# A change to a kernel

A Trainium2 kernel in raw Bass. Each change is traced through the code before it is run; then its result is given, and at the end why.

## The inputs

From the reference program:

~~~python
kernel_name = 'mk_seq_postln_d1_jaxref_r4_426656'
_drawn_inputs = setup_inputs
def setup_inputs(seed: int=0):
    np.random.seed(seed)
    _w = jnp.asarray
    def _L0_attn_setup():
        import jax, jax.numpy as jnp
        import numpy as np
        from jax import lax
        H = 16
        MB = 16
        LR = 1.0
        ROPE_BASE = 10000.0
        LN_EPS = 1e-05
        def _rotate_half(u):
            u1, u2 = jnp.split(u, 2, axis=-1)
            return jnp.concatenate([-u2, u1], axis=-1)
        key = jax.random.key(seed)
        ks = jax.random.split(key, 4)
        B, S, D = (4, 1024, 512)
        x = jax.random.normal(ks[0], (B, S, D), dtype=jnp.float32)
        scale = 1.0 / np.sqrt(D)
        Wk = jax.random.normal(ks[1], (D, D), dtype=jnp.float32) * scale
        Wv = jax.random.normal(ks[2], (D, D), dtype=jnp.float32) * scale
        Wo = jax.random.normal(ks[3], (D, D), dtype=jnp.float32) * scale
        ln_gamma = jnp.ones((D,), dtype=jnp.float32)
        ln_beta = jnp.zeros((D,), dtype=jnp.float32)
        return {'x': x, 'Wk': Wk, 'Wv': Wv, 'Wo': Wo, 'ln_gamma': ln_gamma, 'ln_beta': ln_beta}
    _L0_attn_in = _L0_attn_setup()
    def _L0_ffn_setup():
        import jax, jax.numpy as jnp
        import numpy as np
        H = 512
        E = 8
        TOPK = 2
        I_MOE = 256
        I_SH = 1024
        def _silu_and_mul(gu):
            g, u = jnp.split(gu, 2, axis=-1)
            return jax.nn.silu(g) * u
        key = jax.random.key(seed)
        ks = jax.random.split(key, 6)
        s = lambda *sh: 1.0 / np.sqrt(sh[-2])
        hidden_states = jax.random.normal(ks[0], (2, 256, H), dtype=jnp.float32)
        w_gate = jax.random.normal(ks[1], (H, E), dtype=jnp.float32) * (1.0 / np.sqrt(H))
        w_gate_up = jax.random.normal(ks[2], (E, H, 2 * I_MOE), dtype=jnp.float32) * (1.0 / np.sqrt(H))
        w_down = jax.random.normal(ks[3], (E, I_MOE, H), dtype=jnp.float32) * (1.0 / np.sqrt(I_MOE))
        w_sh_gate_up = jax.random.normal(ks[4], (H, 2 * I_SH), dtype=jnp.float32) * (1.0 / np.sqrt(H))
        w_sh_down = jax.random.normal(ks[5], (I_SH, H), dtype=jnp.float32) * (1.0 / np.sqrt(I_SH))
        return {'hidden_states': hidden_states, 'w_gate': w_gate, 'w_gate_up': w_gate_up, 'w_down': w_down, 'w_sh_gate_up': w_sh_gate_up, 'w_sh_down': w_sh_down}
    _L0_ffn_in = _L0_ffn_setup()
    _d = {'L0_attn_x': _L0_attn_in['x'], 'L0_attn_Wk': _L0_attn_in['Wk'], 'L0_attn_Wv': _L0_attn_in['Wv'], 'L0_attn_Wo': _L0_attn_in['Wo'], 'L0_attn_ln_gamma': _L0_attn_in['ln_gamma'], 'L0_attn_ln_beta': _L0_attn_in['ln_beta'], 'L0_ffn_w_gate': _L0_ffn_in['w_gate'], 'L0_ffn_w_gate_up': _L0_ffn_in['w_gate_up'], 'L0_ffn_w_down': _L0_ffn_in['w_down'], 'L0_ffn_w_sh_gate_up': _L0_ffn_in['w_sh_gate_up'], 'L0_ffn_w_sh_down': _L0_ffn_in['w_sh_down']}
    _x0 = _d['L0_attn_x']
    _d['L0_attn_x'] = jax.random.normal(jax.random.fold_in(jax.random.key(seed), 1), (4, 512, 512), dtype=_x0.dtype)
    del _x0
    return _d
def setup_inputs(seed=0):
    import zlib
    import numpy as np
    out = dict(_drawn_inputs(seed))
    spreads = {'L0_attn_ln_gamma': (1.0, 0.2), 'L0_attn_ln_beta': (0.0, 0.1)}
    factors = {}
    for name, (base, spread) in spreads.items():
        noise = np.random.default_rng([zlib.crc32(name.encode()), seed]).standard_normal(out[name].shape)
        drawn = base * np.exp(spread * noise) if base else spread * noise
        out[name] = jnp.asarray(drawn.astype(out[name].dtype))
    for name, factor in factors.items():
        out[name] = (out[name] * factor).astype(out[name].dtype)
    return out
~~~

## The kernel

This version passes the check below. Parts that the changes do not touch are left out, as marked.

~~~python
from contextlib import ExitStack
import numpy as np
import concourse.bass as bass
from concourse import mybir
F32 = mybir.dt.float32
F32R = mybir.dt.float32r
ALU = mybir.AluOpType
ACT = mybir.ActivationFunctionType
AX = mybir.AxisListType.X
# ... lines 10 to 15 stand in the diff
    def __init__(self, sem):
        self.sem, self.count, self.items, self.seen = sem, 0, [], {}
    def wait(self, *tokens):
        for t in tokens:
            if t is None:
                continue
            sem, value = t
            if self.seen.get(id(sem), 0) < value:
                self.seen[id(sem)] = value
                self.items.append(("w", sem, value))
    def op(self, fn, *tokens, inc=True):
        self.wait(*tokens)
        self.items.append(("i", fn, self.sem if inc else None, 1))
        if inc:
            self.count += 1
            return (self.sem, self.count)
        return None
    def dma(self, out, in_, stream, *tokens):
        self.wait(*tokens)
        stream.count += 16
        self.items.append(("i", lambda e: e.dma_start(out, in_), stream.sem, 16))
        return (stream.sem, stream.count)
    def play(self, eng):
        for it in self.items:
# ... lines 40 to 45 left out
class Stream:
    def __init__(self, sem):
        self.sem, self.count = sem, 0
def program(nc, xT, xtok, wkT, wvT, woT, gam, bet, wg, wgu, wd, wsgu, wsd, cosd, sind, maskd, negid, identd, lowd, constd, upd, out):
    ctx = ExitStack()
    with ctx:
        def sem(name):
            return ctx.enter_context(nc.semaphore(name))
        def sb(stack, name, shape, dt=F32):
            return stack.enter_context(nc.sbuf_tensor(name, [128] + shape, dt))
        PE, DV, AC, PO, SP = (Queue(sem(n)) for n in ("s_pe", "s_dve", "s_act", "s_pool", "s_sp"))
        bank = [ctx.enter_context(nc.psum_tensor(f"bank{i}", [128, 512], F32)) for i in range(8)]
        x1 = sb(ctx, "x1", [NT, 512])
        ident = sb(ctx, "ident", [128])
        RAW = sb(ctx, "RAW", [2, 4096])
        GH = sb(ctx, "GH", [2, 4, 512], F32R)
        GL = sb(ctx, "GL", [2, 4, 512], F32R)
# ... lines 63 to 65 left out
        comb = sb(ctx, "comb", [NT, 8])
# ... lines 67 to 70 left out
        mv = sb(ctx, "mv", [4, 2])
        rstd = sb(ctx, "rstd", [4, 2])
        d_const = Stream(sem("d_const"))
        t_ident = SP.dma(ident[:], identd, d_const)
# ... lines 75 to 81 stand in the diff
        loaded, gdone_, ddone_, gused, dused = {}, {}, {}, {}, {}
        eid_tok = [None]
        graw = RAW[:, :, 0:2048].rearrange("p a (k n) -> p a k n", k=4)
        draw = RAW[:, :, 2048:3072].rearrange("p a (k n) -> p a k n", k=2)
        DH = xh[:].rearrange("p (a k) n -> p a k n", a=2)
# ... lines 87 to 99 stand in the diff
                loaded[w] = SP.dma(draw[:, p, :, :], chunked(wsd[n * 256:n * 256 + 256, :]), d_raw[p])
            else:
                SP.wait(eid_tok[0])
                s = d_raw[p]
                s.count += 32
                def both(e):
                    v = e.value_load(eid[0:1, n:n + 1], min_val=0, max_val=7)
                    e.dma_start(graw[:, p, :, :], wgu[bass.ds(v, 1), :, :].rearrange("a (k p) n -> p (a k) n", p=128)).then_inc(s.sem, 16)
# ... lines 108 to 125 stand in the diff
            a = AC.op(lambda e: e.activation(hi, src, ACT.Copy), *tokens, *free)
# ... lines 127 to 162 stand in the diff
        d_wvk = [Stream(sem(f"d_wv{k}")) for k in range(4)]
        d_xt = [Stream(sem("d_xt0")), Stream(sem("d_xt1"))]
        stage = KK[:, 1, :, :]
# ... lines 166 to 180 left out
        for k in range(4):
            ws[0, k] = split(WH[:, 0, k, :], WL[:, 0, k, :], stage[:, 0, 512 * k:512 * k + 512], t_wk[k])
            xs[0, k] = split(xh[:, k, :], xl[:, k, :], xr[:, k, :], t_x[k])
# ... lines 184 to 190 stand in the diff
        t_bias, t_wos = [None], []
        def wo_bias():
            for k in range(4):
                t = PE.op(lambda e, k=k: e.matmul(bank[6][:], betr[:, k, :], wor[:, k, :], start=(k == 0), stop=(k == 3)),
                          tbk, t_wo, inc=(k == 3))
# ... lines 196 to 198 left out
        t_wog = [None]
# ... lines 200 to 204 left out
        free = {i: () for i in range(8)}
        scan_done = {}
        def project(q, u):
            j, hg, par = u % 2, u // 2, q % 2
# ... lines 209 to 220 left out
            if j == 0:
# ... lines 222 to 233 left out
                def rest2(s2):
                    s3 = DV.op(lambda e: e.tensor_tensor(kT, shuf[:], t1[:], ALU.add), s2, p, t_stage_free, *gone)
                    s4 = DV.op(lambda e: e.transpose(kst, kT), s3, *gone)
# ... lines 237 to 243 stand in the diff
                    ready[q].append(s)
            return rest
        kfree = []
# ... lines 247 to 253 left out
        rtok = [None, None]
# ... lines 255 to 260 left out
        def scan_z(n, h):
            q, par = n // 8, (n // 8) % 2
            last = None
            for pp in range(4):
                hg, bp = 2 * h + pp // 2, pp % 2
                for g in range(4):
                    c0 = hg * 512 + (n % 8) * 64 + bp * 32
                    last = PE.op(lambda e, g=g, c0=c0, pp=pp: e.matmul(
                        bank[h][32 * g:32 * g + 32, pp * 64:pp * 64 + 64], KK[32 * g:32 * g + 32, par, 0, c0:c0 + 32],
                        W[h][32 * g:32 * g + 32, pp * 64:pp * 64 + 64], start=True, stop=True),
                        wtok[h], rtok[h], *(ready[q] if n % 8 == 0 else ()), inc=(pp == 3 and g == 3))
            ztok[h] = last
        def scan_r(n, h):
# ... lines 274 to 280 stand in the diff
            r3 = rr.rearrange("p (a c) -> p a c", a=4)
            rtok[h] = DV.op(lambda e: e.tensor_tensor(r3, r3, mb, ALU.mult), s, t_c2)
            rdone[n, h] = rtok[h]
        rdone = {}
        def scan_g(n, h):
            par, i = (n // 8) % 2, n // 2
            for pp in range(4):
                hg, bp = 2 * h + pp // 2, pp % 2
                for g in range(4):
                    c0 = hg * 512 + (n % 8) * 64 + bp * 32
                    last = PE.op(lambda e, g=g, c0=c0, pp=pp: e.matmul(
# ... lines 292 to 298 left out
        gdone = {}
        state = {}
        mvfree = {}
        def norm_stats(src, tok, slot):
            a = DV.op(lambda e: e.bn_stats(st[:, slot, :], src), tok, mvfree.get(slot))
            b = DV.op(lambda e: e.bn_aggr(mv[:, slot, :], st[:, slot, :]), a)
            c = PO.op(lambda e: e.tensor_scalar(rstd[:, slot, 0:1], mv[:, slot, 1:2], EPS, None, ALU.add), b)
            return PO.op(lambda e: e.tensor_tensor(rstd[:, slot, 1:2], rstd[:, slot, 0:1], mhalf[:], ALU.pow), c, t_mh)
        def out_rows(i):
            par = (i // 4) % 2
            rd = (rdone[2 * i, 0], rdone[2 * i, 1], rdone[2 * i + 1, 0], rdone[2 * i + 1, 1])
# ... lines 310 to 316 stand in the diff
                    zo, zz.rearrange("p (g b) e -> p g b e", g=4), vv.rearrange("p (g b) e -> p g b e", g=4), ALU.add),
                    a, state.get("zT"))
            zst_done[i] = b
# ... lines 320 to 322 left out
        def zt(i):
            state["zT"] = DV.op(lambda e: e.transpose(zT[:], zst[:].rearrange("p a b c d -> p (a b c d)")), state["zst"], state.get("T1"))
        def t_one(i):
            b = 6
            for g in range(4):
                t = PE.op(lambda e, g=g: e.transpose(bank[b][:, g * 128:g * 128 + 128], zT[:, g * 128:g * 128 + 128], ident[:]),
                          state["zT"], *free[b], inc=(g == 3))
            state["T1"] = t
        def stats_one(i):
# ... lines 332 to 338 stand in the diff
            for g in range(4):
                t = PE.op(lambda e, g=g: e.transpose(bank[b][:, g * 128:g * 128 + 128], xn[:, g * 128:g * 128 + 128], ident[:]),
                          state["xn"], *free[b], inc=(g == 3))
            state["T2"] = t
            hi, src = oh[:].rearrange("p a b -> p (a b)"), bank[b][:]
            state["oh"] = AC.op(lambda e: e.activation(hi, src, ACT.Copy), t, state.get("WO"))
        def lo_two(i):
# ... lines 346 to 354 stand in the diff
            for k in range(4):
                for aa, ww in ((oh, OH), (oh, OL), (ol, OH)):
                    n += 1
                    t = PE.op(lambda e, k=k, aa=aa, ww=ww, n=n: e.matmul(bank[b][:], aa[:, k, :], ww[:, k, :], start=(n == 1), stop=(n == 12)),
# ... lines 359 to 373 stand in the diff
                t = PE.op(lambda e, g=g: e.transpose(bank[b][:, g * 128:g * 128 + 128], x1[:, i, g * 128:g * 128 + 128], ident[:]),
                          x1done[i], *free[b], inc=(g == 3))
            a = AC.op(lambda e: e.activation(x1f[:].rearrange("p a b -> p (a b)"), bank[b][:], ACT.Copy), t, state.get("R"))
            free[b] = (a,)
            state["x1f"] = a
        def router(i):
            b = 6
            for k in range(4):
                t = PE.op(lambda e, k=k: e.matmul(bank[b][:, 0:8], x1f[:, k, :], wgs[:, k, :], start=(k == 0), stop=(k == 3)),
                          state["x1f"], t_c2, *free[b], inc=(k == 3))
# ... lines 384 to 390 stand in the diff
        later = []
        def split_x(q, k, tok):
            a = AC.op(lambda e: e.activation(xh[:, k, :], xr[:, k, :], ACT.Copy), tok, last_unit[0])
            b = DV.op(lambda e: e.tensor_tensor(xl[:, k, :], xr[:, k, :], xh[:, k, :].bitcast(F32), ALU.subtract), a, tok, last_unit[0])
            xs[q, k] = (a, b)
        def slot(n):
# ... lines 397 to 402 left out
            if q + 1 < NB:
                if loc in (0, 1):
                    if loc == 0:
                        last_unit[0] = (PE.sem, PE.count)
# ... lines 407 to 413 left out
            if q + 1 < NB and loc in UNIT_SLOTS:
                later.append(project(q + 1, UNIT_SLOTS.index(loc)))
            if n == 0:
# ... lines 417 to 431 stand in the diff
                    for h in (0, 1):
                        scan_z(step, h)
                        scan_r(step, h)
                else:
# ... lines 436 to 485 stand in the diff
        def routing():
# ... lines 487 to 493 stand in the diff
            other = pr[:].unsqueeze(2).to_broadcast([128, NT, 8, 8])
# ... lines 495 to 528 stand in the diff
                                                cst[:, 0:8].unsqueeze(1).to_broadcast([128, 8, 8]), ALU.is_gt), cc, t_c3)
            c = DV.op(lambda e: e.tensor_reduce(ce[:, 0, :], v[:, 0:64].rearrange("p (a b) -> p a b", a=8), AX, ALU.add), c)
            cur, nxt = 0, 1
# ... lines 532 to 536 left out
            v2 = v[:, 64:64 + 8 * RT].rearrange("p (a b) -> p a b", b=8)
            x = DV.op(lambda e: e.tensor_tensor(v2, ce[:, up, :].unsqueeze(1).to_broadcast([128, RT, 8]),
                                                cst[:, 8:8 + RT].unsqueeze(2).to_broadcast([128, RT, 8]), ALU.is_le), c)
# ... lines 540 to 553 stand in the diff
                a = DV.op(lambda e, j=j: e.tensor_reduce(red[:, j, :], pr[:], AX, ALU.add), a)
                a = DV.op(lambda e, j=j: e.tensor_copy(SI[:, j, :], red[:, j, :]), a)
# ... lines 556 to 574 stand in the diff
            for j in range(2):
                gather(j)
# ... lines 577 to 671 stand in the diff
        rdone_, ydone = {}, {}
        def turn_r(j):
            p = j % 2
            toks = []
# ... lines 676 to 709 left out
        def down_r(j):
# ... lines 711 to 713 left out
            for h in range(2):
# ... lines 715 to 726 left out
                s = j * 256 + h * 128
                yfree[yslot] = SP.dma(yd[s:s + 128, :], yv, d_yy[yslot], a)
            lastdown[p] = t
# ... lines 730 to 737 stand in the diff
                load(j + 6)
                if j + 1 < RT:
# ... lines 740 to 749 left out
        t_y = tuple((s.sem, s.count) for s in d_yy)
        ytok = {}
        def fetch(i):
            p = i % 2
            PO.wait(wtoks["SI"], yfree2[p], *t_y)
            s = d_ya[p]
            for j in range(2):
                s.count += 16
                PO.items.append(("i", lambda e, j=j: e.indirect_dma_start(
                    xg[:, p, j, :], None, yd, bass.IndirectOffsetOnAxis(ap=SI[:, j, i:i + 1], axis=0)), s.sem, 16))
            ytok[i] = (s.sem, s.count)
        def join(i):
            p = i % 2
# ... lines 763 to 769 stand in the diff
                fetch(i + 2)
        def finish(tiles):
            ts = [norm_stats(x1[:, i, :], acc_tok[i], i % 4) for i in tiles]
            for i, t in zip(tiles, ts):
# ... lines 774 to 776 left out
                last = SP.dma(out[i * 128:i * 128 + 128, :], x1[:, i, :], d_out, f)
# ... lines 778 to 782 left out
        seq = [(base + n, q) for n in range(4) for q in (2, 3)]
# ... lines 784 to 804 left out
        SP.wait(last_out)
# ... lines 806 to 823 left out
    fr = (np.arange(512, dtype=np.float32)[:, None] * inv[None, :]).astype(np.float32)
# ... lines 825 to 829 left out
    mask = ((rows[:, None] % 32) // 16 == np.arange(64)[None, :] // 32).astype(np.float32)
# ... lines 831 to 837 left out
def kernel(**inputs):
# ... lines 839 to 856 left out
    for name, a in arrays:
        a = np.ascontiguousarray(a)
        given[f"in_{name}"] = a
        args.append(nc.dram_tensor(f"in_{name}", a.shape, mybir.dt.from_np(a.dtype), kind="ExternalInput").ap())
    args.append(nc.dram_tensor("out_x", (2048, 512), F32, kind="ExternalOutput").ap())
# ... lines 862 to 864 left out
~~~

## The check

Each version is built for the chip and then run in the instruction-level simulator with its race detector on. The run must end, and the outputs must be finite and agree with the reference within bounds. A version can fail by a data race, a semaphore race, a deadlock, NaN or inf, wrong values, a read of memory that it has not written, or a refusal by the build. The simulator fills memory that was never written with NaN and refuses most reads of bytes that still belong to an earlier tile. The race detector takes semaphore waits and drains, with what follows from them, as order. Queue order serves between TensorE's matmuls and transposes, except in the row-tile case below; on another engine it does not order a compute instruction's write after an earlier compute instruction's read, whatever the distance. It also counts as data races, when nothing orders them, two engines on one PSUM bank and 32-partition quadrant, reads included; two matmuls from different row tiles of one tiling mode into one bank and quadrant; and two Pool instructions in which different Q7 cores both read or both write the same 16 partitions, the cores being counted from each operand's start partition. A wait on an engine's compute instruction covers its earlier compute instructions. Most reads of SBUF or PSUM bytes last written under another tensor's name are refused, padding included.

## Change 1, to the kernel above

~~~diff
--- before.py
+++ after.py
@@ -10,6 +10,7 @@
 NT = 16
 NB = 4
 EPS = 1e-5
+DRAIN = 2.3
 RT = 23
 SLOTS = RT * 256
 class Queue:
@@ -75,7 +76,7 @@
         x1d = nc.dram_tensor("x1d", (2048, 512), F32, kind="Internal").ap()
         idxd = nc.dram_tensor("idxd", (SLOTS, 1), F32, kind="Internal").ap()
         yd = nc.dram_tensor("yd", (SLOTS, 512), F32, kind="Internal").ap()
-        d_x1d, d_zero = Stream(sem("d_x1d")), Stream(sem("d_zero"))
+        d_x1d, d_zero = [Stream(sem(f"d_x1d{k}")) for k in range(NB)], Stream(sem("d_zero"))
         items = [("sh", n) for n in range(4)] + [("ex", j) for j in range(RT)] + [("sh", n) for n in range(4)]
         eid = ctx.enter_context(nc.sbuf_tensor("eid", [128, RT], mybir.dt.int32))
         d_raw = [Stream(sem("d_raw0")), Stream(sem("d_raw1"))]
@@ -87,13 +88,16 @@
         DL = xl[:].rearrange("p (a k) n -> p a k n", a=2)
         def chunked(ap):
             return ap.rearrange("(k p) n -> p k n", p=128)
+        def rawp(w):
+            return w % 2 if w > 1 else 0
         def load(w):
             kind, n = items[w]
-            p = w % 2
-            if w < 2:
-                SP.wait(*scan_done[2 + w])
+            p = rawp(w)
+            if w in (0, 3):
+                SP.wait(*scan_done[2 + p])
             else:
-                SP.wait(*gdone_[w - 2], *ddone_[w - 2])
+                before = {1: 0, 2: 1}.get(w, w - 2)
+                SP.wait(*gdone_[before], *ddone_[before])
             if kind == "sh":
                 SP.dma(graw[:, p, :, 0:256], chunked(wsgu[:, n * 256:n * 256 + 256]), d_raw[p])
                 SP.dma(graw[:, p, :, 256:512], chunked(wsgu[:, 1024 + n * 256:1280 + n * 256]), d_raw[p])
@@ -108,18 +112,18 @@
                     return e.dma_start(draw[:, p, :, :], wd[bass.ds(v, 1), :, :].rearrange("a (k p) n -> p (a k) n", p=128))
                 SP.items.append(("i", both, s.sem, 16))
                 loaded[w] = (s.sem, s.count)
-        def split_g(w):
+        def split_g(w, ks=(0, 2)):
             p = w % 2
             f = (gused[w - 2],) if w >= 2 else (a_last[0],)
-            out = ()
-            for k in range(0, 4, 2):
-                out += split(GH[:, p, k:k + 2, :], GL[:, p, k:k + 2, :], graw[:, p, k:k + 2, :], loaded[w], free=f)
+            out = gdone_.get(w, ())
+            for k in ks:
+                out += split(GH[:, p, k:k + 2, :], GL[:, p, k:k + 2, :], graw[:, rawp(w), k:k + 2, :], loaded[w], free=f)
             gdone_[w] = out
         def split_d(w):
             p = w % 2
             f = (dused[w - 2],) if w >= 2 else (a_last[0],)
-            a = AC.op(lambda e: e.activation(DH[:, p, :, :], draw[:, p, :, :], ACT.Copy), loaded[w], *f)
-            b = PO.op(lambda e: e.tensor_tensor(DL[:, p, :, :], draw[:, p, :, :], DH[:, p, :, :].bitcast(F32), ALU.subtract), a, loaded[w], *f)
+            a = AC.op(lambda e: e.activation(DH[:, p, :, :], draw[:, rawp(w), :, :], ACT.Copy), loaded[w], *f)
+            b = PO.op(lambda e: e.tensor_tensor(DL[:, p, :, :], draw[:, rawp(w), :, :], DH[:, p, :, :].bitcast(F32), ALU.subtract), a, loaded[w], *f)
             ddone_[w] = (a, b)
         a_last = [None]
         def split(hi, lo, src, *tokens, free=()):
@@ -127,36 +131,62 @@
             b = DV.op(lambda e: e.tensor_tensor(lo, src, hi.bitcast(F32), ALU.subtract), a, *tokens, *free)
             return a, b
         pa = ExitStack()
+        size = {"late": 0, "first": 0}
+        def part(stack, key, name, shape, dt=F32):
+            size[key] += int(np.prod(shape))
+            return sb(stack, name, shape, dt)
         WH, WL = GH, GL
-        OH = sb(pa, "OH", [4, 512], F32R)
-        OL = sb(pa, "OL", [4, 512], F32R)
+        KK = RAW[:].rearrange("p a (b n) -> p a b n", b=2)
+        vst1 = part(pa, "late", "vst1", [8, 256])
+        r = part(pa, "late", "r", [2, 2, 512])
+        OH = part(pa, "late", "OH", [4, 512], F32R)
+        OL = part(pa, "late", "OL", [4, 512], F32R)
+        mask = part(pa, "late", "mask", [64])
+        za = part(pa, "late", "za", [2, 256])
+        zst = part(pa, "late", "zst", [4, 2, 2, 32])
+        zT = part(pa, "late", "zT", [512])
+        W = [part(pa, "late", "WA", [256]), part(pa, "late", "WB", [256])]
+        xn = part(pa, "late", "xn", [512])
+        oh = part(pa, "late", "oh", [4, 128], F32R)
+        ol = part(pa, "late", "ol", [4, 128], F32R)
+        bias = part(pa, "late", "bias", [512])
+        x1f = part(pa, "late", "x1f", [4, 128])
+        wgs = part(pa, "late", "wgs", [4, 8])
+        vst0 = sb(pa, "vst0", [8, 256])
+        vst = (vst0, vst1)
         xr = sb(pa, "xr", [4, 512])
-        KK = RAW[:].rearrange("p a (b n) -> p a b n", b=2)
-        vst = sb(pa, "vst", [2, 8, 256])
         kS = sb(pa, "kS", [512])
         shuf = sb(pa, "shuf", [512])
         t1 = sb(pa, "t1", [512])
         cosT = sb(pa, "cosT", [512])
         sinT = sb(pa, "sinT", [512])
-        mask = sb(pa, "mask", [64])
         negi = sb(pa, "negi", [256])
-        r = sb(pa, "r", [2, 2, 512])
-        za = sb(pa, "za", [2, 256])
-        zst = sb(pa, "zst", [4, 2, 2, 32])
-        zT = sb(pa, "zT", [512])
-        W = [sb(pa, "WA", [256]), sb(pa, "WB", [256])]
-        xn = sb(pa, "xn", [512])
-        oh = sb(pa, "oh", [4, 128], F32R)
-        ol = sb(pa, "ol", [4, 128], F32R)
-        xt = sb(pa, "xt", [2, 512])
-        xb = sb(pa, "xb", [512])
-        bias = sb(pa, "bias", [512])
-        betr = sb(pa, "betr", [4, 128])
-        x1p = sb(pa, "x1p", [512])
-        x1f = sb(pa, "x1f", [4, 128])
         gams = sb(pa, "gams", [4])
         bets = sb(pa, "bets", [4])
-        wgs = sb(pa, "wgs", [4, 8])
+        pa.close()
+        XH1 = part(ctx, "first", "XH1", [4, 512], F32R)
+        XL1 = part(ctx, "first", "XL1", [4, 512], F32R)
+        xg = part(ctx, "first", "xg", [2, 2, 512])
+        RH = part(ctx, "first", "RH", [2, 4, 256], F32R)
+        RL = part(ctx, "first", "RL", [2, 4, 256], F32R)
+        cst = part(ctx, "first", "cst", [8 + RT + NT])
+        ups = part(ctx, "first", "ups", [256])
+        pr, ex, sel, c0, c1, tot, pre = (part(ctx, "first", n, [NT, 8]) for n in ("pr", "ex", "sel", "c0", "c1", "tot", "pre"))
+        cmp_ = part(ctx, "first", "cmp", [NT, 64])
+        red = part(ctx, "first", "red", [3, NT])
+        ce = sb(ctx, "ce", [3, 8])
+        WW = sb(ctx, "WW", [2, NT])
+        SI = ctx.enter_context(nc.sbuf_tensor("SI", [128, 2, NT], mybir.dt.uint32))
+        idxs = sb(ctx, "idxs", [128])
+        idxu = ctx.enter_context(nc.sbuf_tensor("idxu", [128, 2 * RT], mybir.dt.uint32))
+        if size["late"] > size["first"]:
+            sb(ctx, "pad", [size["late"] - size["first"]])
+        XH0 = sb(ctx, "XH0", [4, 512], F32R)
+        XL0 = sb(ctx, "XL0", [4, 512], F32R)
+        XH, XL = (XH0, XH1), (XL0, XL1)
+        ah = sb(ctx, "ah", [2, 2, 512], F32R)
+        al = sb(ctx, "al", [2, 2, 512], F32R)
+        sg = sb(ctx, "sg", [2, 512])
         d_x, d_wo, d_c2 = (Stream(sem(n)) for n in ("d_x", "d_wo", "d_c2"))
         d_xk = [Stream(sem(f"d_xk{k}")) for k in range(4)]
         d_wkk = [Stream(sem(f"d_wk{k}")) for k in range(4)]
@@ -184,7 +214,8 @@
         for k in range(4):
             ws[1, k] = split(WH[:, 1, k, :], WL[:, 1, k, :], stage[:, 1, 512 * k:512 * k + 512], t_wv[k])
         t_stage_free = ws[1, 3][1]
-        DV.op(lambda e: e.memset(betr[:], 1.0))
+        betr = xn[:].rearrange("p (k n) -> p k n", k=4)
+        DV.op(lambda e: e.memset(betr, 1.0))
         tb = (DV.sem, DV.count)
         for k in range(4):
             tbk = DV.op(lambda e, k=k: e.tensor_scalar(betr[:, k, :], betr[:, k, :], bets[:, k:k + 1], None, ALU.mult), tb, t_c2)
@@ -237,7 +268,7 @@
                     kfree[:] = [s3]
                     ready[q].append(s4)
             else:
-                vv = vst[:, par, :, 64 * hg:64 * hg + 64]
+                vv = vst[par][:, :, 64 * hg:64 * hg + 64]
                 def rest():
                     s = DV.op(lambda e: e.transpose(vv, bank[b][:].rearrange("p (n x) -> p n x", n=8)), t, *gone)
                     free[b] = (s,)
@@ -274,7 +305,7 @@
             par, i = (n // 8) % 2, n // 2
             rr = r[:, i % 2, n % 2, 256 * h:256 * h + 256]
             r4 = rr.rearrange("p (a b e) -> p a b e", a=4, b=2)
-            vb = vst[:, par, n % 8, 128 * h:128 * h + 128].rearrange("p (a e) -> p a e", a=4).unsqueeze(2).to_broadcast([128, 4, 2, 32])
+            vb = vst[par][:, n % 8, 128 * h:128 * h + 128].rearrange("p (a e) -> p a e", a=4).unsqueeze(2).to_broadcast([128, 4, 2, 32])
             s = DV.op(lambda e: e.tensor_tensor(r4, bank[h][:, 0:256].rearrange("p (a b e) -> p a b e", a=4, b=2), vb, ALU.subtract),
                       ztok[h], zst_done.get(i - 2))
             mb = mask[:].unsqueeze(1).to_broadcast([128, 4, 64])
@@ -310,7 +341,7 @@
             for m in range(2):
                 rr = r[:, i % 2, m, :].rearrange("p (a b e) -> p a b e", a=8, b=2)
                 zz = za[:, m, :].rearrange("p (a e) -> p a e", a=8)
-                vv = vst[:, par, (2 * i + m) % 8, :].rearrange("p (a e) -> p a e", a=8)
+                vv = vst[par][:, (2 * i + m) % 8, :].rearrange("p (a e) -> p a e", a=8)
                 a = PO.op(lambda e, rr=rr, zz=zz: e.tensor_tensor(zz, rr[:, :, 0, :], rr[:, :, 1, :], ALU.add), *rd)
                 zo = zst[:, :, m, :, :]
                 b = PO.op(lambda e, zz=zz, vv=vv, zo=zo: e.tensor_tensor(
@@ -332,7 +363,7 @@
             state["n1"] = norm_stats(bank[6][:], state["T1"], 0)
         def norm_one(i):
             state["xn"] = DV.op(lambda e: e.tensor_scalar(xn[:], bank[6][:], mv[:, 0, 0:1], rstd[:, 0, 1:2], ALU.subtract, ALU.mult),
-                                state["n1"], state.get("T2"))
+                                state["n1"], state.get("T2"), t_wog[0])
             free[6] = (state["xn"],)
         def t_two(i):
             b = 7
@@ -346,9 +377,11 @@
             lo, hi, src = ol[:].rearrange("p a b -> p (a b)"), oh[:].rearrange("p a b -> p (a b)").bitcast(F32), bank[7][:]
             state["ol"] = DV.op(lambda e: e.tensor_tensor(lo, src, hi, ALU.subtract), state["oh"], state.get("WO"))
             free[7] = (state["oh"], state["ol"])
+        def fetch_x(i):
+            xtok_in[i] = SP.dma(x1[:, i, :], xtok[i * 128:i * 128 + 128, :], d_xt[i % 2], state.get(("xb", i - 2)), *(t_wos if i >= 12 else ()))
+        xtok_in = {}
         def residual(i):
-            tx = SP.dma(xt[:, i % 2, :], xtok[i * 128:i * 128 + 128, :], d_xt[i % 2], state.get(("xb", i - 2)))
-            state["xb", i] = PO.op(lambda e: e.tensor_tensor(xb[:], xt[:, i % 2, :], bias[:], ALU.add), tx, t_bias[0], state.get("x1p"))
+            state["xb", i] = PO.op(lambda e: e.tensor_tensor(x1[:, i, :], x1[:, i, :], bias[:], ALU.add), xtok_in[i], t_bias[0])
         def t_wo_(i):
             b = 7
             n = 0
@@ -359,15 +392,15 @@
                               state["oh"], state["ol"], *t_wos, *free[b], inc=(n == 12))
             state["WO"] = t
         def stats_two(i):
-            state["x1p"] = DV.op(lambda e: e.tensor_tensor(x1p[:], bank[7][:], xb[:], ALU.add), state["WO"], state["xb", i], state.get("x1"))
-            free[7] = (state["x1p"],)
-            state["n2"] = norm_stats(x1p[:], state["x1p"], 1)
+            a = DV.op(lambda e: e.tensor_tensor(x1[:, i, :], bank[7][:], x1[:, i, :], ALU.add), state["WO"], state["xb", i])
+            free[7] = (a,)
+            state["n2"] = norm_stats(x1[:, i, :], a, 1)
         def norm_two(i):
-            state["x1"] = DV.op(lambda e: e.tensor_scalar(x1[:, i, :], x1p[:], mv[:, 1, 0:1], rstd[:, 1, 1:2], ALU.subtract, ALU.mult),
+            state["x1"] = DV.op(lambda e: e.tensor_scalar(x1[:, i, :], x1[:, i, :], mv[:, 1, 0:1], rstd[:, 1, 1:2], ALU.subtract, ALU.mult),
                                 state["n2"])
             x1done[i] = state["x1"]
-            state["x1d"] = SP.dma(x1d[i * 128:i * 128 + 128, :], x1[:, i, :], d_x1d, state["x1"])
-        x1done = {}
+            t_x1d[i // 4] = SP.dma(x1d[i * 128:i * 128 + 128, :], x1[:, i, :], d_x1d[i // 4], state["x1"])
+        x1done, t_x1d = {}, {}
         def t_three(i):
             b = 7
             for g in range(4):
@@ -384,7 +417,83 @@
             state["R"] = t
             state["lg"] = AC.op(lambda e: e.activation(logits[:, i, :], bank[b][:, 0:8], ACT.Copy), t)
             free[b] = (state["lg"],)
-        STAGES = [(3, False, out_rows), (4, False, zt), (5, True, t_one), (6, False, stats_one), (8, False, residual),
+        early = []
+        xfree = [None, None]
+        xtok_ = {}
+        def turn_x(i):
+            b, h, c = 4 + i % 2, (i // 4) % 2, (i % 4) * 128
+            for g in range(4):
+                t = PE.op(lambda e, g=g: e.transpose(bank[b][:, g * 128:g * 128 + 128], x1[:, i, g * 128:g * 128 + 128], ident[:]),
+                          x1done[i], *free[b], inc=(g == 3))
+            free[b] = split(XH[h][:, :, c:c + 128], XL[h][:, :, c:c + 128], bank[b][:].rearrange("p (a b) -> p a b", a=4), t, free=(xfree[h], *early, *(scan_done[3] if h and i < 8 else ())))
+            xtok_[i] = free[b]
+        adone, ahp, acc_tok = {}, {}, {}
+        sgfree = [None, None]
+        lastdown = [None, None]
+        turns = {"g": 0, "a": 0, "scan over": False, "A over": False}
+        def act_part(bg, bu, w, cols, tg, tu, hi, lo, fr):
+            a = AC.op(lambda e: e.activation(sg[:, w, 0:cols], bank[bg][:, 0:cols], ACT.Silu), tg, sgfree[w])
+            free[bg] = (a,)
+            m = DV.op(lambda e: e.tensor_tensor(sg[:, w, 0:cols], sg[:, w, 0:cols], bank[bu][:, 0:cols], ALU.mult), a, tu)
+            free[bu] = (m,)
+            s = split(hi, lo, sg[:, w, 0:cols], m, free=fr)
+            sgfree[w] = s[1]
+            return s
+        def gate_up_steps(w, q):
+            p, ap, h = w % 2, turns["a"] % 2, q % 2
+            turns["a"] += 1
+            ahp[w, q] = ap
+            out = ()
+            for fc in range(2):
+                toks = []
+                g2 = turns["g"] % 2
+                turns["g"] += 1
+                pair = ((0, 1), (2, 3))[g2] if turns["scan over"] else (4, 5)
+                for half in range(2):
+                    b = pair[half]
+                    n = 0
+                    for k in range(4):
+                        c = half * 256 + fc * 128
+                        for wt, xx in ((GH, XH), (GH, XL), (GL, XH)):
+                            n += 1
+                            t = PE.op(lambda e, b=b, k=k, c=c, wt=wt, xx=xx, n=n: e.matmul(
+                                bank[b][:], wt[:, p, k, c:c + 128], xx[h][:, k, :], start=(n == 1), stop=(n == 12)),
+                                *free[b], *gdone_[w], *(t2 for i in range(4 * q, 4 * q + 4) for t2 in xtok_[i]), inc=(n == 12))
+                    toks.append(t)
+                    if half == 0:
+                        yield 2.6
+                out += act_part(*pair, g2, 512, toks[0], toks[1], ah[:, ap, fc, :], al[:, ap, fc, :], (lastdown[ap],))
+                adone[w, q] = out
+                gused[w] = t
+                if items[w][1] == 3:
+                    xfree[h] = t
+                yield 2.6
+        def down_steps(w, q):
+            p, ap = w % 2, ahp[w, q]
+            for j in range(4):
+                i = 4 * q + j
+                b = 4 + j if turns["A over"] else 4 + j % 2
+                n = 0
+                for k in range(2):
+                    for aa, ww in ((ah, DH), (ah, DL), (al, DH)):
+                        n += 1
+                        t = PE.op(lambda e, b=b, k=k, j=j, aa=aa, ww=ww, n=n: e.matmul(
+                            bank[b][:], aa[:, ap, k, j * 128:j * 128 + 128], ww[:, p, k, :], start=(n == 1), stop=(n == 6)),
+                            *adone[w, q], *ddone_[w], *free[b], inc=(n == 6))
+                d = DV.op(lambda e, b=b, i=i: e.tensor_tensor(x1[:, i, :], bank[b][:], x1[:, i, :], ALU.add),
+                          t, acc_tok.get(i), xtok_[i][1], t_x1d[i // 4])
+                acc_tok[i] = d
+                free[b] = (d,)
+                lastdown[ap] = t
+                dused[w] = t
+                yield 1.3
+        def gate_up(w, q):
+            for _ in gate_up_steps(w, q):
+                extra()
+        def down(w, q):
+            for _ in down_steps(w, q):
+                pass
+        STAGES = [(3, False, fetch_x), (3, False, out_rows), (4, False, zt), (5, True, t_one), (6, False, stats_one), (8, False, residual),
                   (7, False, norm_one), (8, True, t_two), (9, False, lo_two), (10, True, t_wo_), (11, False, stats_two),
                   (12, False, norm_two), (13, True, t_three), (15, True, router)]
         UNIT_SLOTS = (3, 4, 7, 8, 9, 11, 12, 13)
@@ -417,15 +526,64 @@
                 wo_bias()
             if n in (2, 4, 5, 6):
                 wo_split((2, 4, 5, 6).index(n))
-            if n == 52:
+            if n == 48:
                 load(0)
-            if n == 56:
+            if n == 49:
+                early[:] = [(Q.sem, Q.count) for Q in (PE, DV, AC, PO)]
                 a_last[0] = last_proj[0]
-                split_g(0)
+            if 49 <= n < 53:
+                turn_x(n - 49)
+            if n in (51, 52):
+                split_g(0, (2 * (n - 51),))
+            if n == 53:
                 split_d(0)
+                load(1)
+            if n in (57, 58):
+                split_g(1, (2 * (n - 57),))
+            if n == 59:
+                split_d(1)
+                load(2)
+            if n == 64:
+                turns["scan over"] = True
+                for h in (0, 1):
+                    free[h], free[2 + h] = (rtok[h],), (gdone[31, h],)
+                load(3)
+            if n == LAST:
+                ends[:] = [(Q.sem, Q.count) for Q in (PE, DV, AC, PO)]
+            budget[0] += FILL.get(n, 0)
+            while budget[0] > 0:
+                budget[0] -= next(fill)
+        def shared_01():
+            yield from gate_up_steps(0, 0)
+            yield from gate_up_steps(1, 0)
+            yield from down_steps(0, 0)
+            for i in range(4, 8):
+                turn_x(i)
+                yield 0.4
+            yield from gate_up_steps(0, 1)
+            yield from down_steps(1, 0)
+            split_g(2)
+            yield from gate_up_steps(1, 1)
+            yield from down_steps(0, 1)
+            split_d(2)
+            split_g(3)
+            yield from gate_up_steps(2, 0)
+            yield from down_steps(1, 1)
+            split_d(3)
+            yield from gate_up_steps(2, 1)
+            yield from down_steps(2, 0)
+            yield from gate_up_steps(3, 0)
+            yield from down_steps(2, 1)
+            yield from gate_up_steps(3, 1)
+        FILL = {54: 2.6, 55: 2.6, 56: 2.6, 57: 2.6, 59: 2.6, 61: 2.6, 63: 2.6}
+        FILL.update({n: DRAIN for n in range(64, 76)})
+        budget = [0.0]
+        fill = shared_01()
+        LAST = 4 * NT + 11
+        ends = []
         last_unit = [None]
         xraw = {1: SP.dma(xr[:], chunked(xT[:, 512:1024]), d_x, *(t for k in range(4) for t in xs[0, k]))}
-        for n in range(4 * NT + 16):
+        for n in range(LAST + 1):
             step, half = n // 2, n % 2
             if step < 32:
                 if half == 0:
@@ -436,50 +594,14 @@
                     for h in (0, 1):
                         scan_g(step, h)
             slot(n)
-        ends = [(Q.sem, Q.count) for Q in (PE, DV, AC, PO)]
-        pa.close()
-        XH = sb(ctx, "XH", [4, 1024], F32R)
-        XL = sb(ctx, "XL", [4, 1024], F32R)
-        ah = sb(ctx, "ah", [2, 2, 512], F32R)
-        al = sb(ctx, "al", [2, 2, 512], F32R)
-        sg = sb(ctx, "sg", [2, 512])
-        xg = sb(ctx, "xg", [2, 2, 512])
-        RH = sb(ctx, "RH", [2, 4, 256], F32R)
-        RL = sb(ctx, "RL", [2, 4, 256], F32R)
-        cst = sb(ctx, "cst", [8 + RT + NT])
-        ups = sb(ctx, "ups", [256])
-        pr = sb(ctx, "pr", [NT, 8])
-        ex = sb(ctx, "ex", [NT, 8])
-        sel = sb(ctx, "sel", [NT, 8])
-        c0 = sb(ctx, "c0", [NT, 8])
-        c1 = sb(ctx, "c1", [NT, 8])
-        tot = sb(ctx, "tot", [NT, 8])
-        pre = sb(ctx, "pre", [NT, 8])
-        cmp_ = sb(ctx, "cmp", [NT, 64])
-        ce = sb(ctx, "ce", [3, 8])
-        red = sb(ctx, "red", [3, NT])
-        WW = sb(ctx, "WW", [2, NT])
-        SI = ctx.enter_context(nc.sbuf_tensor("SI", [128, 2, NT], mybir.dt.uint32))
-        idxs = sb(ctx, "idxs", [128])
-        idxu = ctx.enter_context(nc.sbuf_tensor("idxu", [128, 2 * RT], mybir.dt.uint32))
+        turns["A over"] = True
         d_xg = [Stream(sem("d_xg0")), Stream(sem("d_xg1"))]
         d_ya = [Stream(sem("d_ya0")), Stream(sem("d_ya1"))]
         d_out, d_idx, d_scat = (Stream(sem(n)) for n in ("d_out", "d_idx", "d_scat"))
-        for Q in (PE, DV, AC, PO, SP):
+        for Q in (DV, AC, PO, SP):
             Q.wait(*ends)
-        free = {i: () for i in range(8)}
         t_c3 = SP.dma(cst[:], constd, d_c2)
         t_c3 = SP.dma(ups[:], upd, d_c2)
-        xfree = [None]
-        def turn_x(i):
-            b = 4 + i % 2
-            for g in range(4):
-                t = PE.op(lambda e, g=g: e.transpose(bank[b][:, g * 128:g * 128 + 128], x1[:, i, g * 128:g * 128 + 128], ident[:]),
-                          *free[b], inc=(g == 3))
-            c = (i % 8) * 128
-            free[b] = split(XH[:, :, c:c + 128], XL[:, :, c:c + 128], bank[b][:].rearrange("p (a b) -> p a b", a=4), t, free=(xfree[0],))
-            xtok_[i] = free[b]
-        xtok_ = {}
         wtoks = {}
         def bc(ap):
             return ap.unsqueeze(2).to_broadcast([128, NT, 8])
@@ -487,7 +609,7 @@
             a = DV.op(lambda e: e.tensor_reduce(red[:, 0, :], logits[:], AX, ALU.max))
             a = DV.op(lambda e: e.tensor_tensor(pr[:], logits[:], bc(red[:, 0, :]), ALU.subtract), a)
             a = AC.op(lambda e: e.activation(ex[:], pr[:], ACT.Exp), a)
-            yield
+            yield 0
             a = DV.op(lambda e: e.tensor_reduce(red[:, 1, :], ex[:], AX, ALU.add), a)
             a = DV.op(lambda e: e.reciprocal(red[:, 2, :], red[:, 1, :]), a)
             a = DV.op(lambda e: e.tensor_tensor(pr[:], ex[:], bc(red[:, 2, :]), ALU.mult), a)
@@ -495,34 +617,36 @@
             own = pr[:].unsqueeze(3).to_broadcast([128, NT, 8, 8])
             c4 = cmp_[:].rearrange("p t (a b) -> p t a b", a=8)
             b = DV.op(lambda e: e.tensor_tensor(c4, other, own, ALU.is_equal), a)
-            yield
+            yield 0
             lw = low[:].rearrange("p a b -> p (a b)").unsqueeze(1).to_broadcast([128, NT, 64])
             b = DV.op(lambda e: e.tensor_tensor(cmp_[:], cmp_[:], lw, ALU.mult), b)
+            yield 0
             b = DV.op(lambda e: e.tensor_reduce(c0[:], c4, AX, ALU.add), b)
-            yield
+            yield 0
             c = DV.op(lambda e: e.tensor_tensor(c4, other, own, ALU.is_gt), b)
+            yield 0
             c = DV.op(lambda e: e.tensor_reduce(c1[:], c4, AX, ALU.add), c)
-            yield
+            yield 0
             c = DV.op(lambda e: e.tensor_tensor(c0[:], c0[:], c1[:], ALU.add), c)
             s = DV.op(lambda e: e.tensor_scalar(sel[:], c0[:], 2.0, None, ALU.is_lt), c)
             m0 = DV.op(lambda e: e.tensor_scalar(ex[:], c0[:], 0.0, None, ALU.is_equal), c)
+            c = DV.op(lambda e: e.tensor_tensor(pr[:], pr[:], sel[:], ALU.mult), s)
+            c = DV.op(lambda e: e.tensor_reduce(red[:, 0, :], pr[:], AX, ALU.add), c)
+            c = DV.op(lambda e: e.reciprocal(red[:, 1, :], red[:, 0, :]), c)
+            c = DV.op(lambda e: e.tensor_tensor(comb[:], pr[:], bc(red[:, 1, :]), ALU.mult), c)
+            yield 1
             tp = PE.op(lambda e: e.matmul(bank[6][:, 0:128], ups[:, 0:128], sel[:].rearrange("p t e -> p (t e)"), start=True, stop=True), s, t_c3, *free[6])
             t2 = PE.op(lambda e: e.matmul(bank[7][:, 0:128], ups[:, 128:256], sel[:].rearrange("p t e -> p (t e)"), start=True, stop=True), s, t_c3, *free[7])
             t = DV.op(lambda e: e.tensor_copy(tot[:], bank[7][:, 0:128].rearrange("p (t e) -> p t e", e=8)), t2)
             tp = DV.op(lambda e: e.tensor_copy(pre[:], bank[6][:, 0:128].rearrange("p (t e) -> p t e", e=8)), tp)
             free[7], free[6] = (t,), (tp,)
-            c = DV.op(lambda e: e.tensor_tensor(pr[:], pr[:], sel[:], ALU.mult), s)
-            c = DV.op(lambda e: e.tensor_reduce(red[:, 0, :], pr[:], AX, ALU.add), c)
-            c = DV.op(lambda e: e.reciprocal(red[:, 1, :], red[:, 0, :]), c)
-            c = DV.op(lambda e: e.tensor_tensor(comb[:], pr[:], bc(red[:, 1, :]), ALU.mult), c)
-            yield
+            yield 0
             cur, nxt, cc = tot, c1, t
             for d in (1, 2, 4, 8):
                 x = DV.op(lambda e, cur=cur, nxt=nxt, d=d: e.tensor_copy(nxt[:, 0:d, :], cur[:, 0:d, :]), cc)
                 cc = DV.op(lambda e, cur=cur, nxt=nxt, d=d: e.tensor_tensor(nxt[:, d:NT, :], cur[:, d:NT, :], cur[:, 0:NT - d, :], ALU.add), x, cc)
                 cur, nxt = nxt, (c0 if nxt is c1 else c1)
             incl, spare = cur, nxt
-            yield
             v = cmp_[:].rearrange("p t a -> p (t a)")
             c = DV.op(lambda e: e.tensor_tensor(v[:, 0:64].rearrange("p (a b) -> p a b", a=8),
                                                 incl[:, NT - 1, :].unsqueeze(2).to_broadcast([128, 8, 8]),
@@ -540,14 +664,14 @@
             x = DV.op(lambda e: e.tensor_reduce(idxs[:, 0:RT], v2, AX, ALU.add), x)
             x = DV.op(lambda e: e.tensor_scalar(eid[:], idxs[:, 0:RT], 7.0, None, ALU.min), x)
             eid_tok[0] = x
-            yield
+            yield 0
             c = DV.op(lambda e: e.tensor_tensor(ce[:, other_, :], ce[:, up, :], ce[:, 0, :], ALU.subtract), c)
             c = DV.op(lambda e: e.tensor_scalar(ce[:, other_, :], ce[:, other_, :], 256.0, None, ALU.mult), c)
             x = DV.op(lambda e: e.tensor_tensor(incl[:], incl[:], tot[:], ALU.subtract), c)
             x = DV.op(lambda e: e.tensor_tensor(incl[:], incl[:], pre[:], ALU.add), x, tp)
             x = DV.op(lambda e: e.tensor_tensor(incl[:], incl[:], ce[:, other_, :].unsqueeze(1).to_broadcast([128, NT, 8]), ALU.add), x)
             m1 = DV.op(lambda e: e.tensor_tensor(sel[:], sel[:], ex[:], ALU.subtract), m0, t, t2)
-            yield
+            yield 0
             b = None
             for j, mm, tm in ((0, ex, m0), (1, sel, m1)):
                 a = DV.op(lambda e, mm=mm: e.tensor_tensor(pr[:], incl[:], mm[:], ALU.mult), x, tm, b)
@@ -556,19 +680,16 @@
                 b = DV.op(lambda e, mm=mm: e.tensor_tensor(pr[:], comb[:], mm[:], ALU.mult), a)
                 b = DV.op(lambda e, j=j: e.tensor_reduce(WW[:, j, :], pr[:], AX, ALU.add), b)
             wtoks["SI"], wtoks["WW"] = a, b
-            yield
+            yield 0
             PO.wait(a, t_idx0, t_c3)
             for i in range(NT):
                 for j in range(2):
                     d_scat.count += 16
                     PO.items.append(("i", lambda e, i=i, j=j: e.indirect_dma_start(
                         idxd, bass.IndirectOffsetOnAxis(ap=SI[:, j, i:i + 1], axis=0), cst[:, 8 + RT + i:9 + RT + i], None), d_scat.sem, 16))
-                if i % 4 == 3:
-                    yield
             ti = SP.dma(idxs[0:2 * RT, :], idxd.rearrange("(c p) a -> c (p a)", p=128), d_idx, (d_scat.sem, d_scat.count), eid_tok[0])
             wtoks["idxs"] = ti
-            yield
-            yield
+            yield 99
             t = PE.op(lambda e: e.transpose(bank[7][:, 0:2 * RT], idxs[0:2 * RT, :], ident[0:2 * RT, 0:2 * RT]), ti, *free[7])
             wtoks["idx"] = DV.op(lambda e: e.tensor_copy(idxu[:], bank[7][:, 0:2 * RT]), t)
             free[7] = (wtoks["idx"],)
@@ -577,95 +698,27 @@
         gtok = {}
         xgfree = [None, None]
         def gather(j):
-            PO.wait(wtoks["idx"], state_x1d, xgfree[j % 2])
+            PO.wait(wtoks["idx"], *t_x1d.values(), xgfree[j % 2])
             s = d_xg[j % 2]
             for h in range(2):
                 s.count += 16
                 PO.items.append(("i", lambda e, h=h: e.indirect_dma_start(
                     xg[:, j % 2, h, :], None, x1d, bass.IndirectOffsetOnAxis(ap=idxu[:, 2 * j + h:2 * j + h + 1], axis=0)), s.sem, 16))
             gtok[j] = (s.sem, s.count)
-        state_x1d = state["x1d"]
-        adone, downs = {}, {}
-        acc_tok = {}
-        sgfree = [None, None]
-        lastdown = [None, None]
-        state = {"g": 0}
-        def act_part(bg, bu, w, cols, tg, tu, hi, lo, fr):
-            a = AC.op(lambda e: e.activation(sg[:, w, 0:cols], bank[bg][:, 0:cols], ACT.Silu), tg, sgfree[w])
-            free[bg] = (a,)
-            m = DV.op(lambda e: e.tensor_tensor(sg[:, w, 0:cols], sg[:, w, 0:cols], bank[bu][:, 0:cols], ALU.mult), a, tu)
-            free[bu] = (m,)
-            s = split(hi, lo, sg[:, w, 0:cols], m, free=fr)
-            sgfree[w] = s[1]
-            return s
-        def gate_up(w, q):
-            p, ap = w % 2, q % 2
-            out = ()
-            qc = (q % 2) * 512
-            for fc in range(2):
-                toks = []
-                g2 = state["g"] % 2
-                state["g"] += 1
-                for half in range(2):
-                    b = 2 * g2 + half
-                    n = 0
-                    for k in range(4):
-                        c = half * 256 + fc * 128
-                        for wt, xx in ((GH, XH), (GH, XL), (GL, XH)):
-                            n += 1
-                            t = PE.op(lambda e, b=b, k=k, c=c, wt=wt, xx=xx, n=n: e.matmul(
-                                bank[b][:], wt[:, p, k, c:c + 128], xx[:, k, qc:qc + 512], start=(n == 1), stop=(n == 12)),
-                                *free[b], *gdone_[w], *(t2 for i in range(4 * q, 4 * q + 4) for t2 in xtok_[i]), inc=(n == 12))
-                    toks.append(t)
-                out += act_part(2 * g2, 2 * g2 + 1, g2, 512, toks[0], toks[1], ah[:, ap, fc, :], al[:, ap, fc, :], (lastdown[ap],))
-                extra()
-            adone[w, q] = out
-            gused[w] = t
-            if items[w][1] == 3:
-                xfree[0] = t
-        def down(w, q):
-            p, ap = w % 2, q % 2
-            for j in range(4):
-                i = 4 * q + j
-                b = 4 + j
-                n = 0
-                for k in range(2):
-                    for aa, ww in ((ah, DH), (ah, DL), (al, DH)):
-                        n += 1
-                        t = PE.op(lambda e, b=b, k=k, j=j, aa=aa, ww=ww, n=n: e.matmul(
-                            bank[b][:], aa[:, ap, k, j * 128:j * 128 + 128], ww[:, p, k, :], start=(n == 1), stop=(n == 6)),
-                            *adone[w, q], *ddone_[w], *free[b], inc=(n == 6))
-                d = DV.op(lambda e, b=b, i=i: e.tensor_tensor(x1[:, i, :], bank[b][:], x1[:, i, :], ALU.add),
-                          t, acc_tok.get(i), xtok_[i][1], state_x1d)
-                acc_tok[i] = d
-                free[b] = (d,)
-            lastdown[ap] = t
-            dused[w] = t
         route = routing()
-        pull = [True]
+        pull, pause = [True], [0]
         def extra():
-            if pull[0]:
-                pull[0] = next(route, "end") != "end"
-        load(1)
-        for i in range(4):
-            turn_x(i)
-        seq = [(w, q) for w in range(4) for q in (0, 1)]
-        for n, (w, q) in enumerate(seq):
-            gate_up(w, q)
-            if n == 0:
-                for i in range(4, 8):
-                    turn_x(i)
-                split_g(1)
-                split_d(1)
-            if n:
-                down(*seq[n - 1])
-            if q == 0 and w and w + 1 < 4:
-                split_g(w + 1)
-                split_d(w + 1)
-            if q == 0 and w + 2 < 4:
-                load(w + 2)
+            if pause[0]:
+                pause[0] -= 1
+            elif pull[0]:
+                steps = next(route, None)
+                pull[0], pause[0] = steps is not None, steps or 0
+        for _ in fill:
+            extra()
         while pull[0]:
             extra()
+        for _ in down_steps(3, 0):
+            pass
         load(4)
         load(5)
         split_g(4)
@@ -730,8 +783,11 @@
             dused[w] = t
         yfree = {}
         d_yy = [Stream(sem(f"d_y{k}")) for k in range(4)]
+        last = down_steps(3, 1)
+        next(last), next(last)
         turn_r(0)
-        down(*seq[-1])
+        for _ in last:
+            pass
         split_d(4)
         for j in range(RT + 1):
             if j < RT:
@@ -763,7 +819,7 @@
             a = acc_tok.get(i)
             for j in range(2):
                 a = DV.op(lambda e, j=j: e.scalar_tensor_tensor(out=x1[:, i, :], in0=xg[:, p, j, :], scalar=WW[:, j, i:i + 1], in1=x1[:, i, :],
-                                                               op0=ALU.mult, op1=ALU.add), ytok[i], a, wtoks["WW"], xtok_[i][1], state_x1d)
+                                                               op0=ALU.mult, op1=ALU.add), ytok[i], a, wtoks["WW"], xtok_[i][1], t_x1d[i // 4])
             acc_tok[i] = a
             yfree2[p] = a
             if i + 2 < NT:
~~~

### Trace

1. Hunks, in order.
- `DRAIN` constant. `d_x1d` becomes four streams.
- `rawp`: items 0, 1, 2 use RAW half 0, item 3 uses half 1; `load` waits change. `split_g` can run in parts.
- SBUF: "late" tensors first, then `vst0`, `xr`, `kS` and so on; `pa.close()` moves up; `XH1 … sg` lie over the old bytes while phase A still runs.
- `betr` becomes a view of `xn`; `vst` becomes a tuple.
- `xt`, `xb`, `x1p` go; `fetch_x`, `residual`, `stats_two`, `norm_two` work in `x1[:, i, :]`.
- `turn_x`, `gate_up_steps`, `down_steps` move into the slots on banks 4, 5, later 0–3.
- `slot` gains loads, splits and `fill`; `ends` is taken in slot 75; PE no longer waits on it; `free` is not reset.
- `routing` yields numbers; `extra` pauses; the tail drives `down_steps(3, 1)` in two parts.

2. Layout, in fp32 words from the base of `pa`. Late: 4 × 2048 (`vst1`, `r`, `OH`, `OL`) = 8192, + 64 + 3 × 512 + 2 × 256 + 5 × 512 + 32 = 12896. First: 5 × 2048 + 47 + 256 + 896 + 1024 + 48 = 12511. `ce, WW, SI, idxs, idxu` add 24 + 32 + 32 + 128 + 46 = 262, pad 385, so `XH0` starts at about 13158, above 12896. `XH0` and `XL0` run to about 17254, `ah` and `al` to about 21350, `sg` to about 22374. The old peak was `pa` at about 22376 words. The peak hardly moves, so space does not refuse it.

3. What does `XH0` to `al` cover? `vst0` (12896–14944), `xr`, `kS`, `shuf`, `t1`, `cosT`, `sinT`, `negi`, `gams`, `bets` (to about 19816). First writer: `turn_x(0)` at n = 49, with `free=(xfree[h], *early, ...)`, where `early` holds the PE, DV, AC and PO counts of slot 49. Tile i runs a stage of offset f at n = 4i + f (the last, `router(15)`, at 75 = `LAST`). The last `vst0` reader is `out_rows(11)` at 47, with scan step 23 at 46/47. The last projection unit is at 32 + 13 = 45, and block 3 must be ready for `scan_z(24)` at 48. All are in `early`. `negi`'s uses are in lines left out. `ah` and `sg` are first written behind `tg`, a matmul that waited on `xtok_`, itself behind `early`.

4. `XH1` covers `vst1` (0–2048) and `XL1` covers `r` (2048–4096). Both are read by Pool in `out_rows(15)`, n = 63; is `turn_x(4)` behind that? The guard adds `scan_done[3]`, whose contents are not printed. Running `fill`: slots 54, 55, 56, 57, 59, 61, 63 take one 2.6 step each, seven of the eight gate-up steps. Slot 64 (2.3) takes the eighth, balance −0.3; 65 takes down j = 0, 1; 66 takes j = 2, 3; 67 has 1.4 and emits `turn_x(4..7)`. `t_one(15)` is on PE at 65, and waits `state["zT"]`, whose transpose waits `state["zst"]`. Taken as the output of `out_rows`, that puts Pool's reads before it; the line setting `zst` is left out, but `zT` needs all of it. PE's later `t` therefore follows those reads, and both AC and DV of `split` wait on `t`. Scan reads on DV precede `rdone`, which `out_rows` waited on. No race follows.

5. The rest of the late region (`xg` over `OH`, `RH`/`RL` over `OL`, `mask` and more, `cst`, `ce`, `SI`) is written after `for Q in (DV, AC, PO, SP): Q.wait(*ends)`. `ends` is set in slot 75's closing lines; the stage dispatch lies in lines left out ahead of it. PE writes no SBUF, so dropping its wait leaves PSUM, held by `free`, and its own reads of SBUF, which wait for their producers' tokens (`x1done[i]` in `turn_x`).

6. RAW and semaphores. `load(0)` at 48 waits `scan_done[2]`; step 23 was issued at 47. `load(1)` at 53 waits `gdone_[0]` and `ddone_[0]`, complete after 51, 52 and 53. `load(2)` at 59 waits item 1's splits (57, 58, 59). `load(3)` at 64 goes to half 1 behind `scan_done[3]`. Three loads share `d_raw[0]`, each issued after readers that waited the previous full count, so no count is filled early. `split_g(2)` comes after `gate_up_steps(0, 1)`, `split_d(2)` after `down_steps(0, 1)`, item 3 likewise. Tokens exist only after emission, so no wait cycle arises.

7. GH/GL were WH/WL: `split_g(0)` waits `a_last[0] = last_proj[0]`, a projection token; units ended by slot 45. DH/DL sit in `xh`/`xl` under the same guard.

8. PSUM. Before the scan ends gate-up uses (4, 5), guarded by `free[b]` of projections and `turn_x`. The half-finished pair at 63/64 keeps `pair` in a local, still (4, 5). From 68 or so (0, 1) and (2, 3) serve, with `free` from `rtok` and `gdone[31, h]`. `gdone[31, h]` is a matmul token, and the AC reads of banks 2, 3 come before it through `wtok[h]`, for which PE waited. Banks 6, 7 enter `down_steps` only after "A over", through `free[6]` and `free[7]`. The Trainium skill's page "PSUM — Partial Sum Buffer" makes even two engines' reads of one bank collide; `split` runs DV after AC, so they do not meet.

9. `x1` as work buffer. `fetch_x(i)` at 4i + 3 waits `xb(i-2)` (4i), which waited that stream's earlier count. Tiles 12 and up wait `t_wos`, which fits Wo staged there; that line is left out. Then `residual` waits the DMA, `stats_two` waits `xb` and WO, `norm_two` waits `n2` after `bn_stats`. In-place operands coincide exactly, so no partial overlap arises.

10. `d_x1d`: four stores per stream; by slot 65 `t_x1d[0]` is 64, the full total. The skill page "DMA: Bandwidth & Descriptors" warns that only the full count shows that data landed; a wait for 64 of 64 meets that. `gather` waits on all four.

11. `betr` in `xn`: PE reads it at n = 0; `norm_one(0)` at 7 follows `T1`, a later PE token. Ordered, under the same tensor name.

12. `ah` halves alternate: (0,0)→0, (1,0)→1, (0,1)→0 after `down(0,0)`, …, (3,1)→1. Eight calls leave the parity even, so the last shared pass equals q % 2 as before. `xfree[h]` is set per half at item 3.

13. Routing: `comb`'s chain moves before the counts; later `pr` writes wait `x`, a later DV token. `yield 0` is not `None`, so `extra` continues; `fill` is far from exhausted at slot 75 (27.6 units after 64).

14. Forecast: a pass. The riskiest access is `XL1` over `r` at slot 67, closed by `t` on PE following `t_one(15)`. Remaining doubt is in lines left out: the uses of `negi`, Wo's staging, and `scan_done`.

Verdict before the run: it passes the check (chance of passing: 81 in 100).

### Result

The version passed the check.

## Why change 1 passed

A near version failed with a semaphore race:

~~~text
SemaphoreRace: SP (I-188) waits for semaphore $136 d_scat >= 128, which can be met by Pool (I-10588) (incremented it to 16), Pool (I-10591) (incremented it to 32), Pool (I-10594) (incremented it to 48), Pool (I-10597) (incremented it to 64), Pool (I-10600) (incremented it to 80), Pool (I-10603) (incremented it to 96), Pool (I-10606) (incremented it to 112), Pool (I-10609) (incremented it to 128) and also by Pool (I-10630) (incremented it to 240), Pool (I-10633) (incremented it to 256), Pool (I-10636) (incremented it to 272), Pool (I-10639) (incremented it to 288), Pool (I-10642) (incremented it to 304), Pool (I-10645) (incremented it to 320), Pool (I-10648) (incremented it to 336), Pool (I-1 [cut]
~~~

From that version to this one (the hunks that bear on the fault; 7 others are left out):

~~~diff
--- before.py
+++ after.py
@@ -686,8 +688,7 @@
                     PO.items.append(("i", lambda e, i=i, j=j: e.indirect_dma_start(
                         idxd, bass.IndirectOffsetOnAxis(ap=SI[:, j, i:i + 1], axis=0), cst[:, 8 + RT + i:9 + RT + i], None), d_scat.sem, 16))
-                if i % 4 == 3:
-                    ti = SP.dma(idxs[0:2 * RT, :], idxd.rearrange("(c p) a -> c (p a)", p=128), d_idx, (d_scat.sem, d_scat.count), eid_tok[0])
+            ti = SP.dma(idxs[0:2 * RT, :], idxd.rearrange("(c p) a -> c (p a)", p=128), d_idx, (d_scat.sem, d_scat.count), eid_tok[0])
             wtoks["idxs"] = ti
-            yield P2
+            yield 99
             t = PE.op(lambda e: e.transpose(bank[7][:, 0:2 * RT], idxs[0:2 * RT, :], ident[0:2 * RT, 0:2 * RT]), ti, *free[7])
             wtoks["idx"] = DV.op(lambda e: e.tensor_copy(idxu[:], bank[7][:, 0:2 * RT]), t)
~~~

It most easily breaks at the read-back of `idxd`. All 32 scatters (`NT` tiles, two each) share `d_scat`, and each adds 16 when its DMA lands. Here the single `ti = SP.dma(idxs[0:2 * RT, :], ...)` follows the loop, so `(d_scat.sem, d_scat.count)` is 32 × 16 = 512. That is the full total, and only all 32 completions can meet it.

The near version issued `ti` under `if i % 4 == 3`, so its waits were 128, 256, 384 and 512. The message names the first: SP (I-188) waits for `d_scat >= 128`, which the eight scatters up to I-10609 can meet "and also" Pool I-10630 and later ones. Pool had issued further scatters on the same semaphore with nothing holding them behind that wait or behind the eight scatters that it counts.

The rule is in the message, and the skill page on DMA gives the hardware ground: DMAs in flight that share one semaphore can fill a count before the earlier one has landed. `d_scat` is held by its full total.

The phase overlays hold by separate lines: `*early` and `scan_done[3]` in `turn_x`, and `Q.wait(*ends)` for DV, AC, PO and SP. The in-place sums of `down_steps` and `join` in `x1` wait for `t_x1d[i // 4]`, whose four stores per stream end at 64.

The trace in hindsight. The forecast was right. Recounted and confirmed: 12896 and 12511 words, `XH0` at about 13158, the end at about 22374 against about 22376, and the `fill` balance that puts `turn_x(4..7)` in slot 67. Step 4 decided the overlay of `XL1` on `r`; step 10 applied the full-count rule to `d_x1d`.

The gap is `d_scat`: no step counted its 32 increments or tested the wait for 512; the near version failed on that semaphore, at its wait for 128. Steps 3, 4, 5 and 9 rested partly on left-out lines (the uses of `negi`, `scan_done`, the setting of `zst`, the stage dispatch, Wo's staging). The pass settles those for the simulator's check.

To carry over. When a change moves a DMA that waits on a semaphore shared by several DMAs in flight, count every increment issued: the wait should be for the full total, or each further increment of that semaphore must be ordered after the wait or after the increments that it counts.
